# A change to a kernel

A Trainium2 kernel in raw Bass. Each change is traced through the code before it is run; then its result is given, and at the end why.

## The inputs

From the reference program:

~~~python
kernel_name = 'mk_lm_tower_d1_tok_ids1024_r4_78b3f8'
~~~

The reference program's inputs, by name, type and shape:

~~~text
x: int32 [32, 128]
L0_tok_embeddings: float32 [50257, 256]
L0_attn_Wk: float32 [256, 256]
L0_attn_bk: float32 [256]
L0_attn_Wq: float32 [256, 256]
L0_attn_bq: float32 [256]
L0_attn_Wv: float32 [256, 256]
L0_attn_bv: float32 [256]
L0_attn_Wlr: float32 [256, 1]
L0_attn_blr: float32 [1]
L0_attn_W1: float32 [256, 256]
L0_attn_b1: float32 [256]
L0_attn_W2: float32 [256, 256]
L0_attn_b2: float32 [256]
L0_ffn_q_node_w: float32 [15, 256]
L0_ffn_q_node_b: float32 [15]
L0_ffn_q_w1: float32 [16, 256, 64]
L0_ffn_q_b1: float32 [16, 64]
L0_ffn_q_w2: float32 [16, 64, 256]
L0_ffn_q_b2: float32 [16, 256]
L0_ffn_k_node_w: float32 [15, 256]
L0_ffn_k_node_b: float32 [15]
L0_ffn_k_w1: float32 [16, 256, 64]
L0_ffn_k_b1: float32 [16, 64]
L0_ffn_k_w2: float32 [16, 64, 256]
L0_ffn_k_b2: float32 [16, 256]
L0_ffn_v_node_w: float32 [15, 256]
L0_ffn_v_node_b: float32 [15]
L0_ffn_v_w1: float32 [16, 256, 64]
L0_ffn_v_b1: float32 [16, 64]
L0_ffn_v_w2: float32 [16, 64, 256]
L0_ffn_v_b2: float32 [16, 256]
~~~

## The kernel

This version passes the check below. Parts that the changes do not touch are left out, as marked.

~~~python
from contextlib import ExitStack
import numpy as np
import concourse.bass as bass
from concourse import mybir
F32 = mybir.dt.float32
BF16 = mybir.dt.bfloat16
I32 = mybir.dt.int32
ALU = mybir.AluOpType
ACT = mybir.ActivationFunctionType
AX = mybir.AxisListType
P = 128
NSEQ, SEQ, D = 32, 128, 256
NTOK = NSEQ * SEQ
NT = NTOK // P
DC = D // P
NTREE, NLEAF, NNODE, HID = 3, 16, 15, 64
NL = NTREE * NLEAF
NN = NTREE * NNODE
# ... lines 19 to 27 stand in the diff
EPS = 1e-5
LR, WD, ADAM_EPS, MAX_ALR = 0.01, 0.01, 1e-8, 0.1
ATT_SCALE = 1.0 / 16.0
R_C1, R_BK, R_BV, R_B2, R_NODE, R_END = 0, 256, 512, 769, 1025, 1025 + NN
C_B2, C_B1, C_BQ, C_BK = 0, 2, 4, 6
def pipelined(eng, n, body, lead=0, lag=3, unroll=U, first=0):
    first, turns = max(first, -(-lag // unroll)), (n - lead) // unroll
    for t in range(-lead, first * unroll):
        body(t, t % unroll, t // unroll, lambda a: 0 <= a < n)
    with eng.Fori(first, turns) as g:
        for k in range(unroll):
            body(g * unroll + k, k, g, lambda a: True)
    for t in range(turns * unroll, n + lag):
        body(t, t % unroll, t // unroll, lambda a: 0 <= a < n)
def wait_count(eng, sem, count):
    if isinstance(count, int):
        if count > 0:
            eng.wait_ge(sem, count)
    else:
        eng.wait_ge(sem, count)
def wait_apart(eng, sem, count, spare):
# ... lines 49 to 55 stand in the diff
        def sem(name):
            return ctx.enter_context(nc.semaphore(name))
        sorted_z = [nc.dram_tensor(f"sorted_z{r}", (ST * P, D), F32).ap() for r in range(NTREE)]
        sorted_o = [nc.dram_tensor(f"sorted_o{r}", (ST * P, D), F32).ap() for r in range(NTREE)]
        h_all = sb("h_all", [P, NT, D])
        big = sb("big", [P, 2, NT * D])
        qt_all = big[:, 0, :].rearrange("p (c t) -> p c t", c=DC)
        z2_all = big[:, 1, :].rearrange("p (t d) -> p t d", d=D)
        qk_all = big[:, :, :].rearrange("p s (t d) -> p s t d", d=D)
# ... lines 65 to 69 left out
        row_area = sb("row_area", [P, R_END])
# ... lines 71 to 74 left out
        spare = sb("spare", [1, 16])
        colsb = sb("colsb", [P, 8])
        newcols = sb("newcols", [P, 4])
        nodew = sb("nodew", [P, DC, NN])
        stat6 = sb("stat6", [P, U, 6])
        mv = sb("mv", [P, U, 2])
        vare = sb("vare", [P, U])
        rstd = sb("rstd", [P, U])
        mhalf = sb("mhalf", [P, U])
        alr = sb("alr", [P, U])
        nbias = sb("nbias", [P, U])
# ... lines 86 to 95 stand in the diff
        w_q = weights[:, 6 * D:8 * D].rearrange("p (c n) -> p c n", c=DC)
        w_1 = weights[:, 8 * D:10 * D].rearrange("p (c n) -> p c n", c=DC)
        w_2 = weights[:, 10 * D:12 * D].rearrange("p (c n) -> p c n", c=DC)
# ... lines 99 to 106 stand in the diff
            at[0] += n * slots
            return src[:, a:a + n * slots].rearrange("p (s n) -> p s n", s=slots)
        z_a, zt_a = cut(D, 4), cut(D, 2)
        h1_a, d_a, u1_a, s1_a, h1t_a = cut(D, 4), cut(D, 2), cut(D, 2), cut(D, 2), cut(D, 2)
        d1_a, s2_a, u2_a = cut(D, 4), cut(D, 2), cut(D, 2)
        w2tmp, d2_a, dh1_a, w1tmp = cut(D, 1), cut(D, 1), cut(D, 1), cut(D, 1)
        dp_a, da2_a, da2t_a, da1_a = cut(D, 4), cut(D, 4), cut(D, 2), cut(D, 2)
        acc_a = cut(2 * D, 1)[:, 0, :]
        assert at[0] <= 48 * D
# ... lines 116 to 128 stand in the diff
        ohsum = cut(NL // 2, 1)[:, 0, :].bitcast(BF16)
        before = cut(NL // 2, 1)[:, 0, :].bitcast(BF16)
        onehot_all = cut(NT * NL // 2, 1)[:, 0, :].bitcast(BF16).rearrange("p (t n) -> p t n", n=NL)
        rank_b = cut(TC * NL, 1)[:, 0, :].rearrange("p (t n) -> p t n", n=NL)
        place = cut(TC * NL, 1)[:, 0, :].rearrange("p (t n) -> p t n", n=NL)
        rows_b = cut(3 * NL, 1)[:, 0, :]
# ... lines 135 to 151 stand in the diff
        p_e, pt_e = cut(P, U, esc), cut(P, 2, esc)
        mx_e, nm_e, sum_e, rec_e = cut(1, 4, esc), cut(1, 4, esc), cut(1, 4, esc), cut(1, 4, esc)
        ps = ctx.enter_context(nc.psum_tensor("ps", [P, 8, 512], F32))
# ... lines 155 to 183 left out
        gsb_ready, gb_ps, gbrow_ready, gw1_ps = sem("gsb_ready"), sem("gb_ps"), sem("gbrow_ready"), sem("gw1_ps")
        chained, upd_ready = sem("chained"), sem("upd_ready")
# ... lines 186 to 191 stand in the diff
        ohsum_ready, before_ready = sem("ohsum_ready"), sem("before_ready")
        pageconst, pageconst_ready, pages_zero = sem("pageconst"), sem("pageconst_ready"), sem("pages_zero")
# ... lines 194 to 196 left out
        off_ready, had_ready, rows_ps, rows_kept = sem("off_ready"), sem("had_ready"), sem("rows_ps"), sem("rows_kept")
        inew_ready = sem("inew_ready")
# ... lines 199 to 210 stand in the diff
        qk_ready = [sem(f"qk_ready{k}") for k in range(U)]
        qkt_ps, qkt_ready, att_ps = sem("qkt_ps"), sem("qkt_ready"), sem("att_ps")
# ... lines 213 to 238 stand in the diff
        @block.sync
        def _(sp):
            sp.dma_start(xidx[:, :], x_t).then_inc(x_ready, 16)
            for dst, src in ((w_kt, chunked(wk_t)), (w_1, chunked(w1)), (colsb[:, :], cols), (rowsf[:, :], rows)):
# ... lines 243 to 249 stand in the diff
            sp.wait_ge(zf_ready, 1)
            for r in range(NTREE):
                fill = sorted_z[r].rearrange("(a p b) d -> a p (b d)", p=P, b=NL * HID // D)
# ... lines 253 to 310 stand in the diff
                    load_qk(t, k)
                s = t - E_LAG
                if ok(s):
                    sk = (k - E_LAG) % U
                    wait_count(sp, out_ready, s + 1)
                    sp.dma_start(out_v[:, bass.ds(s, 1), :], o_e[:, sk:sk + 1, :]).then_inc(out_stored[sk], 16)
            E_LAG = 8
            pipelined(sp, NT, e_body, lag=E_LAG)
            for k in range(U):
                sp.wait_ge(out_stored[k], 16 * (NT // U))
        @block.gpsimd
        def _(pool):
# ... lines 323 to 337 left out
            pool.affine_select(out=ident[:, :], in_=ident[:, :], compare_op=ALU.not_equal, fill=1.0, base=0,
                               pattern=[[-1, P]], channel_multiplier=1).then_inc(const_ready, 1)
            pool.affine_select(out=tri[:, :], in_=onesb[:, :], compare_op=ALU.is_gt, fill=0.0, base=0,
                               pattern=[[1, P]], channel_multiplier=-1).then_inc(const_ready, 1)
            pool.memset(mhalf[:, :], -0.5).then_inc(const_ready, 1)
            pool.affine_select(out=split[:, :], in_=split[:, :], compare_op=ALU.is_ge, fill=0.0, base=-1,
                               pattern=[[-1, 2]], channel_multiplier=1).then_inc(const_ready, 1)
# ... lines 345 to 350 left out
            pool.memset(zeros, 0.0).then_inc(zf_ready, 1)
            def a_body(t, k, g, ok):
# ... lines 353 to 355 left out
                if ok(t):
                    wait_count(pool, u1_ready, t + 1)
                    wait_count(pool, d1_ready, t)
                    pool.tensor_tensor(w1tmp[:, 0, :], s1_a[:, k % 2, :], u1_a[:, k % 2, :], ALU.mult).then_inc(wt1_ready, 1)
# ... lines 360 to 363 left out
                    pool.tensor_tensor(d1_a[:, k, :], s1_a[:, k % 2, :], w1tmp[:, 0, :], ALU.add).then_inc(d1_ready, 1)
# ... lines 365 to 368 left out
                if ok(t - 1):
# ... lines 370 to 372 left out
                    pool.tensor_tensor(acc_a[:, 0:D], acc_a[:, 0:D], da2_a[:, ak, :], ALU.add).then_inc(sum2_done, 1)
                if ok(t - 2):
# ... lines 375 to 377 left out
                    pool.tensor_tensor(acc_a[:, D:2 * D], acc_a[:, D:2 * D], da1_a[:, ak, :], ALU.add).then_inc(sum1_done, 1)
            pool.wait_ge(acc_zero, 1)
            pipelined(pool, NT, a_body, lead=1 + U, first=2)
            def const(ins):
                counted[0] += 1
                ins.then_inc(pageconst, 1)
                pool.wait_ge(pageconst, counted[0])
            counted = [0]
            pool.wait_ge(upd_ready, 2)
            const(pool.memset(tri48, 0.0))
            const(pool.memset(same48, 0.0))
            const(pool.memset(same48[:, 0:NL], 1.0))
            view = same48[:, 0:NL].rearrange("p (r l) -> p r l", r=NTREE)
            const(pool.affine_select(out=view, in_=view, compare_op=ALU.is_ge, fill=0.0, base=0,
                                     pattern=[[-NLEAF, NTREE], [0, NLEAF]], channel_multiplier=1))
            const(pool.affine_select(out=view, in_=view, compare_op=ALU.is_ge, fill=0.0, base=NLEAF - 1,
                                     pattern=[[NLEAF, NTREE], [0, NLEAF]], channel_multiplier=-1))
# ... lines 395 to 403 stand in the diff
                    return rows_b[:, i * NL:(i + 1) * NL].unsqueeze(1).to_broadcast([P, TC, NL])
                pool.wait_ge(inew_ready, b + 1)
                steps = ((row(2), ALU.mult), (row(0), ALU.add), (rank_b, ALU.add),
                         (onehot_all[:, b * TC:(b + 1) * TC, :], ALU.mult))
# ... lines 408 to 410 left out
            def scatter(r, b):
                for t in range(b * TC, (b + 1) * TC):
                    pool.indirect_dma_start(out=sorted_z[r], out_offset=bass.IndirectOffsetOnAxis(ap=sloti[:, t, r:r + 1], axis=0),
                                            in_=z2_all[:, t, :], in_offset=None).then_inc(z_scattered[r], 16)
# ... lines 415 to 425 left out
            for r in range(1, NTREE):
                for b in range(NCH):
                    scatter(r, b)
# ... lines 429 to 444 stand in the diff
                                            ).then_inc(done, 16)
        @block.scalar
        def _(act):
            act.wait_ge(first_ready, 16 * FIRST_LOADS)
            for j in range(3):
                act.copy(bk3[:, :, j], colsb[:, C_BK:C_BK + 2]).then_inc(bk3_ready, 1)
            act.wait_ge(setup_ps, 1)
            act.copy(w_ak[:, :, 0:D], ps_misc.rearrange("p (c n) -> p c n", c=DC)).then_inc(ak_ready, 1)
            def a_body(t, k, g, ok):
                s = t - 2
                if ok(s):
                    wait_count(act, da2t_ps, s + 1)
                    wait_count(act, dh1_ps, s - 1)
                    act.copy(da2t_a[:, k % 2, :], ps_turn).then_inc(da2t_ready, 1)
                s = t - 1
                if ok(s):
                    wait_count(act, h1t_ps, s + 1)
                    wait_count(act, a2_ps, s - 1)
                    act.copy(h1t_a[:, (k - 1) % 2, :], ps_turn).then_inc(h1t_ready, 1)
# ... lines 464 to 467 left out
                if ok(s):
                    wait_count(act, zt_ps, s + 1)
                    wait_count(act, proj_ps, s - 1)
                    act.copy(zt_a[:, (k + 1) % 2, :], ps_turn).then_inc(zt_ready, 1)
                if ok(t):
# ... lines 473 to 477 left out
                    for c in range(DC):
                        act.activation(qt_all[:, c, bass.ds(t * P, P)], ps_qt[:, c * P:(c + 1) * P], ACT.Identity,
                                       bias=colsb[:, C_BQ + c:C_BQ + c + 1]).then_inc(qt_ready, 1)
            pipelined(act, NT, a_body, lead=1)
            act.wait_ge(grad_ps, NT)
            act.wait_ge(z_ready, NT)
            act.copy(g1_sb, ps_g1.rearrange("p (c n) -> p c n", c=DC)).then_inc(gsb_ready, 1)
            act.wait_ge(gb_ps, 1)
            act.copy(gb1_row, ps[0:1, 1, 0:D]).then_inc(gbrow_ready, 1)
            def b_body(c, k, g, ok):
                if ok(c + 1):
                    for j in range(DC):
                        wait_count(act, a1q_ps, (c + 1) * DC + j + 1)
                        wait_count(act, h1q_ready, (c + 1) * DC)
                        act.activation(uq_b[:, j, :], ps[:, j, :], ACT.Silu,
                                       bias=newcols[:, C_B1 + j:C_B1 + j + 1]).then_inc(uq_ready, 1)
# ... lines 494 to 499 left out
                if ok(c - 3):
                    wait_count(act, rank_ps, c - 2)
                    wait_count(act, place_ready, 4 * (c - 3))
                    act.copy(rank_b, ps_rank).then_inc(rank_kept, 1)
                if ok(c):
                    for j in range(DC):
                        wait_count(act, a2q_ps, c * DC + j + 1)
                        wait_count(act, ret_ps, c)
                        act.activation(ret_b[:, j, :], ps[:, 2 + j, :], ACT.Silu,
                                       bias=newcols[:, C_B2 + j:C_B2 + j + 1]).then_inc(uq2_ready, 1)
                if ok(c - 1):
# ... lines 511 to 513 left out
                    for j in range(TC):
                        act.activation(z2_b[:, j, :], h_all[:, bass.ds((c - 1) * TC + j, 1), :].rearrange("p o d -> p (o d)"),
                                       ACT.Identity, bias=nbias[:, j:j + 1], scale=rstd[:, j:j + 1]).then_inc(z2_ready, 1)
                if ok(c - 3):
                    wait_count(act, rows_ps, c - 2)
                    act.copy(rows_b, ps_rows).then_inc(rows_kept, 1)
                if ok(c - 1):
                    wait_count(act, z2_ready, TC * c)
                    act.copy(z2_all[:, bass.ds((c - 1) * TC, TC), :], z2_b[:, :, :]).then_inc(z2_kept, 1)
# ... lines 523 to 546 stand in the diff
                    wait_count(act, qkt_ps, t + 1)
                    wait_count(act, att_ps, t - 1)
                    act.copy(qkt_e[:, k % 2, :], ps[:, k % 2, :]).then_inc(qkt_ready, 1)
# ... lines 550 to 559 left out
        def _(dve):
# ... lines 561 to 574 left out
            dve.tensor_scalar(vare[:, :], mv[:, :, 1], EPS, None, ALU.add).then_inc(var_done, 1)
            def split_rows(a, b):
                row, part, rem = rowsf[:, a:b], scr[0:3, 8 * D + a:8 * D + b].bitcast(BF16)[:, 0:b - a], scr[0:3, 16 * D + a:16 * D + b]
# ... lines 578 to 582 left out
            dve.wait_ge(first_ready, 16 * FIRST_LOADS)
# ... lines 584 to 589 left out
            def a_body(t, k, g, ok):
                k2, km1, km2 = k % 2, (k - 1) % U, (k - 2) % U
                s = t + 1
                if ok(s):
# ... lines 594 to 596 left out
                    dve.tensor_scalar(z_a[:, sk, :], tile_of_h(s), mv[:, sk, 0:1], rstd[:, sk:sk + 1],
                                      ALU.subtract, ALU.mult).then_inc(z_ready, 1)
                    if ok(s + U):
                        wait_count(dve, z_ready, s + 1)
                        wait_apart(dve, emb_ready[sk], (g + (k + 1) // U + 2) * 16, spare[:, sk:sk + 1])
                        dve.bn_stats(stat6[:, sk, :], tile_of_h(s + U)).then_inc(stat_done, 1)
                        wait_apart(dve, stat_done, s + U + 1, spare[:, 4:5])
                        dve.bn_aggr(mv[:, sk, :], stat6[:, sk, :]).then_inc(aggr_done, 1)
                        wait_count(dve, aggr_done, s + U + 1)
                        dve.tensor_scalar(vare[:, sk:sk + 1], mv[:, sk, 1:2], EPS, None, ALU.add).then_inc(var_done, 1)
                s = t - 2
                if ok(s):
                    wait_count(dve, dh1_ps, s + 1)
                    dve.tensor_tensor(dh1_a[:, 0, :], ps_dh1, dp_a[:, km2, :], ALU.add).then_inc(dh1_ready, 1)
# ... lines 611 to 614 left out
                    dve.tensor_tensor(da1_a[:, km2 % 2, :], dh1_a[:, 0, :], d1_a[:, km2, :], ALU.mult).then_inc(da1_ready, 1)
                s = t - 1
                if ok(s):
                    j = km1 % 2
                    wait_count(dve, s2_ready, s + 1)
                    dve.tensor_tensor(u2_a[:, j, :], ps_a2, s2_a[:, j, :], ALU.mult).then_inc(u2_ready, 1)
                    wait_count(dve, u2_ready, s + 1)
                    dve.scalar_tensor_tensor(out=w2tmp[:, 0, :], in0=s2_a[:, j, :], scalar=-1.0, in1=u2_a[:, j, :],
                                             op0=ALU.add, op1=ALU.mult).then_inc(wt2_ready, 1)
# ... lines 624 to 655 left out
            half = "p (c n) -> p c n"
# ... lines 657 to 710 left out
            def slots(b):
# ... lines 712 to 715 left out
                dve.tensor_copy(sloti[:, bass.ds(b * TC, TC), :], slotf).then_inc(slot_ready, 1)
            def ret_add(c, j):
                wait_count(dve, uq2_ready, DC * c + j + 1)
                dve.tensor_tensor(ret_b[:, j, :], ret_b[:, j, :], h1q_b[:, j, :], ALU.add).then_inc(ret_ready, 1)
            def b_body(c, k, g, ok):
                if ok(c):
                    for j in range(DC):
# ... lines 723 to 725 left out
                        dve.tensor_tensor(h1q_b[:, j, :], uq_b[:, j, :], qt_all[:, j, bass.ds(c * CH, CH)], ALU.add
                                          ).then_inc(h1q_ready, 1)
                drain = isinstance(c, int) and c >= NCH
                sooner = drain and c > NCH + 1
# ... lines 730 to 737 left out
                if ok(c - 1):
                    b = c - 1
                    wait_count(dve, z2_ready, TC * b)
# ... lines 741 to 745 left out
                    wait_apart(dve, h2_ready, 2 * (b + 1), spare[:, 5:6])
                    for j in range(TC):
                        dve.bn_stats(stat6[:, j, :], tile_of_h(b * TC + j)).then_inc(stat2_done, 1)
                    wait_apart(dve, stat2_done, TC * (b + 1), spare[:, 6:7])
                    for j in range(TC):
                        dve.bn_aggr(mv[:, j, :], stat6[:, j, :]).then_inc(aggr2_done, 1)
                    wait_count(dve, aggr2_done, TC * (b + 1))
                    dve.tensor_scalar(vare[:, :], mv[:, :, 1], EPS, None, ALU.add).then_inc(var2_done, 1)
# ... lines 754 to 759 left out
                if ok(c - 1):
                    wait_count(dve, rstd2_done, c)
                    dve.scalar_tensor_tensor(out=nbias[:, :], in0=mv[:, :, 0], scalar=-1.0, in1=rstd[:, :],
                                             op0=ALU.mult, op1=ALU.mult).then_inc(nbias_ready, 1)
                if ok(c):
                    ret_add(c, 1)
                if ok(c - 2):
# ... lines 767 to 782 left out
                    level(oh.rearrange("p t (r l) -> p (t r) l", r=NTREE), l3[:, :, :], 8).then_inc(oh_ready, 1)
                    wait_apart(dve, oh_ready, b + 1, spare[:, 8:9])
                    wait_apart(dve, before_ready, b, spare[:, 9:10])
                    with nc.allow_low_precision(reason="counts up to 32 are exact in bfloat16"):
                        dve.tensor_reduce(ohsum, oh.rearrange("p t n -> p n t"), AX.X, ALU.add
                                          ).then_inc(ohsum_ready, 1)
                if drain and c > NCH and ok(c - 3):
                    in_new_page(c - 3)
                    if c == NCH + 2:
                        slots(c - 3)
# ... lines 793 to 821 stand in the diff
                    sk = (k - 1) % U
                    wait_count(dve, att_ps, s + 1)
# ... lines 824 to 826 left out
                    dve.tensor_scalar(nm_e[:, sk, :], mx_e[:, sk, :], -ATT_SCALE, None, ALU.mult).then_inc(nm_ready, 1)
# ... lines 828 to 834 left out
                if ok(s):
# ... lines 836 to 841 left out
                    dve.scalar_tensor_tensor(out=o_e[:, sk:sk + 1, :], in0=ps[:, 6 + sk % 2:7 + sk % 2, 0:D],
                                             scalar=rec_e[:, sk, :], in1=h_all[:, bass.ds(s, 1), :],
                                             op0=ALU.mult, op1=ALU.add).then_inc(out_ready, 1)
            pipelined(dve, NT, e_body, lag=4, first=2)
        @block.tensor
        def _(pe):
            def product(dst, lhs, rhs, last=None, start=True, skip=False):
                for c in range(DC):
                    m = pe.matmul(dst, lhs(c), rhs(c), start=start and c == 0, stop=c == DC - 1 if last is None else last,
                                  skip_group_check=skip)
                return m
            def turn(dst, src, n=DC, step=P):
                for c in range(n):
                    m = pe.transpose(dst[:, c * P:(c + 1) * P], src[:, c * step:(c + 1) * step], ident[:, :])
                return m
            pe.wait_ge(first_ready, 16 * FIRST_LOADS)
# ... lines 858 to 862 left out
            product(ps[0:3, 0, 0:D], lambda c: bk3[:, c, :], lambda c: w_1[:, c, :]).then_inc(setup_ps, 1)
# ... lines 864 to 867 left out
            pe.wait_ge(w_ready, 16 * WLOADS)
            def add_row(dst, col, n):
                return pe.matmul(dst, onesb[0:3, :], rowsb[:, col:col + n], start=False, stop=True)
            def a_body(t, k, g, ok):
# ... lines 872 to 874 left out
                if ok(s):
                    wait_count(pe, da2_ready, s + 1)
                    turn(ps_turn, da2_a[:, (k - 2) % U, :]).then_inc(da2t_ps, 1)
# ... lines 878 to 887 left out
                if ok(s):
                    wait_count(pe, h1_ready, s + 1)
                    wait_count(pe, da2t_ready, s)
                    turn(ps_turn, h1_a[:, (k - 1) % U, :]).then_inc(h1t_ps, 1)
                s = t - 2
                if ok(s):
# ... lines 894 to 896 left out
                    product(ps_dh1, lambda c: da2t_a[:, sk, c * P:(c + 1) * P], lambda c: w_2t[:, c, :]).then_inc(dh1_ps, 1)
# ... lines 898 to 930 left out
            for m in range(DC):
                dst = ps[:, 0, m * D:(m + 1) * D]
# ... lines 933 to 935 left out
            pe.wait_ge(upd_ready, 1)
            def b_body(c, k, g, ok):
                if ok(c + 1):
                    wait_count(pe, uq_ready, DC * (c + 1))
                    for j in range(DC):
                        product(ps[:, j, :], lambda i: w_1[:, i, j * P:(j + 1) * P],
                                lambda i: qt_all[:, i, bass.ds((c + 1) * CH, CH)]).then_inc(a1q_ps, 1)
                if ok(c - 2):
                    b = c - 2
                    wait_count(pe, z2_ready, TC * (b + 1))
                    wait_count(pe, uq2_ready, DC * (min(c, NCH) if isinstance(c, int) else c))
# ... lines 947 to 965 left out
                if ok(c):
                    wait_count(pe, h1q_ready, DC * (c + 1))
                    if isinstance(c, int) and c == 0:
                        pe.wait_ge(upd_ready, 2)
# ... lines 970 to 974 left out
                if ok(c - 2):
# ... lines 976 to 980 left out
                    for j in range(TC):
                        dst = ps[:, 6, j * NL:j * NL + NN]
# ... lines 983 to 990 left out
            def ranks(b):
# ... lines 992 to 1000 left out
                for j in range(TC - 1):
                    pe.matmul(ps[:, 7, (j + 1) * NL:n], onesb[:, :],
                              onehot_all[:, bass.ds(b * TC + j, 1), :].to_broadcast([P, TC - 1 - j, NL]), start=False, stop=j == TC - 2)
                pe.matmul(ps_cnt, before, onesb[:, 0:1], start=True, stop=False)
                pe.matmul(ps_cnt, ohsum, onesb[:, 0:1], start=False, stop=True).then_inc(rank_ps, 1)
            pipelined(pe, NCH, b_body, lead=1, lag=3, unroll=1, first=4)
            pe.wait_ge(owner_ready, NCH)
            pe.wait_ge(rows_kept, NCH)
# ... lines 1009 to 1042 stand in the diff
                    wait_count(pe, qkt_ready, t - 1)
                    turn(ps[:, k % 2, :], qk_e[:, k, :], n=2 * DC).then_inc(qkt_ps, 1)
                s = t - 3
# ... lines 1046 to 1049 left out
                    pe.transpose(ps[:, 4 + j, 0:P], p_e[:, (k - 3) % U, :], ident[:, :]).then_inc(pt_ps, 1)
                s = t - 1
                if ok(s):
# ... lines 1053 to 1060 stand in the diff
                    wait_count(pe, v_gathered[sk], (g + (k - 4) // U + 1) * 16)
                    wait_count(pe, pt_ready, s + 1)
                    wait_count(pe, out_ready, s - 1)
                    pe.matmul(ps[:, 6 + sk % 2, 0:D], pt_e[:, sk % 2, :],
                              v_all[:, bass.ds(s, 1), :].rearrange("p o d -> p (o d)"), start=True, stop=True).then_inc(pv_ps, 1)
            pipelined(pe, NT, e_body, lag=4, first=2)
def kernel(**inputs):
    import concourse.bacc as bacc
    from concourse.bass_utils import run_bass_kernel_spmd
    a = {n: np.asarray(v) for n, v in inputs.items()}
    at = {n[len("L0_attn_"):]: v for n, v in a.items() if n.startswith("L0_attn_")}
# ... lines 1072 to 1078 stand in the diff
        "wk": at["Wk"], "wk_t": at["Wk"].T, "wq": at["Wq"], "wv": np.concatenate([at["Wv"], at["Wlr"]], 1),
        "w1": at["W1"], "w2": at["W2"], "w2_t": at["W2"].T,
# ... lines 1081 to 1089 stand in the diff
    args = [nc.dram_tensor(n, v.shape, mybir.dt.from_np(v.dtype), kind="ExternalInput").ap() for n, v in arrays.items()]
    args.append(nc.dram_tensor("out", (NSEQ, SEQ, D), F32, kind="ExternalOutput").ap())
    tower(nc, *args)
    r = run_bass_kernel_spmd(nc, [arrays], core_ids=[0])
    return r.results[0]["out"]
~~~

## The check

Each version is built for the chip and then run in the instruction-level simulator with its race detector on. The run must end, and the outputs must be finite and agree with the reference within bounds. A version can fail by a data race, a semaphore race, a deadlock, NaN or inf, wrong values, a read of memory that it has not written, or a refusal by the build. The simulator fills memory that was never written with NaN and refuses most reads of bytes that still belong to an earlier tile.

## Change 1, to the kernel above

~~~diff
--- before.py
+++ after.py
@@ -19,9 +19,13 @@
 ST = 48
 NS = NTREE * ST
 U = 4
-UD = 16
+SEG = HID * 2 + 1
+TSEG = NLEAF * SEG
+PAIRS = NS // 2
+TP = ST // 2
 SD = 8
 DS = SD // 2
+WS = 3
 TC = 4
 CH = TC * P
 NCH = NTOK // CH
@@ -49,7 +53,7 @@
     wait_count(eng, sem, count)
     if not isinstance(count, int):
         eng.memset(spare, 0.0)
-def tower(nc, x_t, emb, wk, wk_t, wq, wv, w1, w2, w2_t, rows, cols, node_w, ffn_w1, ffn_b1, ffn_w2, out):
+def tower(nc, x_t, emb, wk, wk_t, wq, wv, w1, w2, w2_t, rows, cols, node_w, ffn_w1, ffn_w2a, ffn_w2b, ffn_b2, ffn_b2v, out):
     with ExitStack() as ctx:
         def sb(name, shape, dt=F32):
             return ctx.enter_context(nc.sbuf_tensor(name, shape, dt))
@@ -86,10 +90,10 @@
         sloti = sb("sloti", [P, NT, NTREE], I32)
         page_i = sb("page_i", [NL, 2], I32)
         leafmap = sb("leafmap", [1, NS], I32)
-        w1_tab = sb("w1_tab", [P, DC, NL * HID])
-        zeros = w1_tab[:, 0, :]
-        esc = w1_tab[:, :, :].rearrange("p c n -> p (c n)")
-        b1_tab = sb("b1_tab", [HID, NL])
+        tab = sb("tab", [P, 3 * NL * SEG])
+        tab3 = tab[:, :].rearrange("p (s m) -> p s m", s=3)
+        esc = tab[:, 0:NL * SEG]
+        zeros = tab[:, 0:NL * HID]
         weights = sb("weights", [P, 16 * D])
         w_ak = weights[:, 0:4 * D].rearrange("p (c n) -> p c n", c=DC)
         w_v = sb("w_v", [P, DC, D + 1])
@@ -99,8 +103,10 @@
         w_2t = weights[:, 12 * D:14 * D].rearrange("p (c n) -> p c n", c=DC)
         w_kt = weights[:, 14 * D:16 * D].rearrange("p (c n) -> p c n", c=DC)
         bk3 = sb("bk3", [P, DC, 3])
-        scr = sb("scr", [P, 48 * D])
-        w2_tab = scr[0:HID + 1, :]
+        scr = tab[:, NL * SEG:3 * NL * SEG]
+        w2a_tab, w2b_tab = scr[:, 0:NL * SEG], scr[:, NL * SEG:2 * NL * SEG]
+        b2_01 = big[:, 0, :]
+        b2_2 = scr.rearrange("p (s m) -> p s m", s=2)[:, :, 0:TSEG]
         at = [0]
         def cut(n, slots, src=scr):
             a = at[0]
@@ -116,13 +122,16 @@
         g1_sb = z_a[:, 0:2, :]
         gb1_row = d_a[0:1, 0, :]
         den_u = h1_a[:, 0:2, :]
-        rec_u = h1_a[:, 2:4, :]
+        rec_u = z_a[:, 2:4, :]
         gb_sb = u1_a[:, 0, 0:4]
         gbd = u1_a[:, 0, 4:8]
         gbr = u1_a[:, 0, 8:12]
-        at[0] = NLEAF * D
+        at[0] = TSEG
         uq_b, h1q_b, ret_b = cut(CH, 2), cut(CH, 2), cut(CH, 2)
-        z2_b, z2t_b = cut(D, TC), cut(D, TC)
+        z2_b = cut(D, TC)
+        assert at[0] <= NL * SEG
+        at[0] = NL * SEG + TSEG
+        z2t_b = cut(D, TC)
         branch = cut(TC * NN, 1)[:, 0, :].bitcast(BF16).rearrange("p (g n e) -> p g n e", n=NNODE, e=2)
         l2 = cut(TC * NTREE * 2, 1)[:, 0, :].bitcast(BF16).rearrange("p (g n) -> p g n", n=4)
         l3 = cut(TC * NTREE * 4, 1)[:, 0, :].bitcast(BF16).rearrange("p (g n) -> p g n", n=8)
@@ -135,17 +144,17 @@
         slotf = cut(TC * NTREE, 1)[:, 0, :].rearrange("p (t r) -> p t r", r=NTREE)
         same48, tri48 = (cut(P, 1)[0:NL, 0, :] for _ in range(2))
         eye128 = cut(NL, 1)[0:NL, 0, :]
-        leaf_no, leaf_row = cut(1, 1)[0:NL, 0, :], cut(NTREE, 1)[0:NL, 0, :]
+        leaf_no, leaf_row = (cut(NTREE, 1)[0:NL, 0, :] for _ in range(2))
         jdx, ended, owner = (cut(ST, 1)[0:NL, 0, :] for _ in range(3))
         diag = cut(3 * NL, 1)[0:NL, 0, :].rearrange("p (i n) -> p i n", n=NL)
         pg = cut(9, 1)[0:NL, 0, :]
         pg_off, pg_had, pg_move, pg_has, pg_new, pg_start, pg_offn, pg_end, pg_any = (pg[:, i:i + 1] for i in range(9))
-        assert at[0] <= 48 * D
+        assert at[0] <= 2 * NL * SEG
         at[0] = 0
         z_d, o_d = cut(D, SD, weights), cut(D, SD, weights)
-        zt_d = w_v[:, :, 0:D]
-        w1_d, ht_d = sb("w1_d", [P, U, DC * HID]), row_area[:, 0:U * P].rearrange("p (s n) -> p s n", s=U)
-        b1_d, w2_d = sb("b1_d", [HID, U]), sb("w2_d", [HID + 1, SD, D])
+        zt_d = row_area[:, 0:4 * D].rearrange("p (s n) -> p s n", s=2)
+        ht_d = w_v[:, :, :].rearrange("p c n -> p (c n)")[:, 0:4 * P].rearrange("p (s n) -> p s n", s=4)
+        w_d = sb("w_d", [P, 2 * WS, 3 * SEG])
         at[0] = 0
         qk_e, qkt_e = cut(2 * D, U, esc), cut(2 * D, 2, esc)
         v_all, o_e = scr[:, 0:NT * D].rearrange("p (t d) -> p t d", d=D), cut(D, U, esc)
@@ -186,6 +195,7 @@
         a1q_ps, uq_ready, h1q_ready, a2q_ps = sem("a1q_ps"), sem("uq_ready"), sem("h1q_ready"), sem("a2q_ps")
         uq2_ready, ret_ready, ret_ps, h2_ready = sem("uq2_ready"), sem("ret_ready"), sem("ret_ps"), sem("h2_ready")
         stat2_done, aggr2_done, var2_done, rstd2_done = sem("stat2_done"), sem("aggr2_done"), sem("var2_done"), sem("rstd2_done")
+        b2_ready, b2v_ready = sem("b2_ready"), sem("b2v_ready")
         z2_ready, z2_kept, z2t_ps, z2t_ready = sem("z2_ready"), sem("z2_kept"), sem("z2t_ps"), sem("z2t_ready")
         score_ps, branch_ready, l2_ready, l3_ready = sem("score_ps"), sem("branch_ready"), sem("l2_ready"), sem("l3_ready")
         oh_ready, rank_ps, rank_kept = sem("oh_ready"), sem("rank_ps"), sem("rank_kept")
@@ -199,12 +209,12 @@
         place_ready, slotf_ready, slot_ready = sem("place_ready"), sem("slotf_ready"), sem("slot_ready")
         nbias_ready, owner_ps, map_ready = sem("nbias_ready"), sem("owner_ps"), sem("map_ready")
         z_scattered = [sem(f"z_scattered{r}") for r in range(NTREE)]
-        w1tab_ready, w2tab_ready = sem("w1tab_ready"), sem("w2tab_ready")
-        ht_one = sem("ht_one")
+        w1tab_ready = sem("w1tab_ready")
+        w2tab_ready = [sem(f"w2tab_ready{r}") for r in range(NTREE)]
         zs_ready = [sem(f"zs_ready{k}") for k in range(U)]
-        w1_ready, b1_ready, w2_ready = sem("w1_ready"), sem("b1_ready"), sem("w2_ready")
+        wd_ready = sem("wd_ready")
         zst_ps, zst_ready, hid_ps, hid_ready = sem("zst_ps"), sem("zst_ready"), sem("hid_ps"), sem("hid_ready")
-        o_ps, o_ready = sem("o_ps"), [sem("o_ready_even"), sem("o_ready_odd")]
+        o_ps, o_ready = sem("o_ps"), sem("o_ready")
         o_stored = [sem(f"o_stored{k}") for k in range(U)]
         q_gathered, k_gathered = sem("q_gathered"), sem("k_gathered")
         v_gathered = [sem(f"v_gathered{k}") for k in range(U)]
@@ -213,26 +223,14 @@
         mx_ready, nm_ready, p_ready, pt_ps = sem("mx_ready"), sem("nm_ready"), sem("p_ready"), sem("pt_ps")
         pt_ready, pv_ps, rec_ready, out_ready = sem("pt_ready"), sem("pv_ps"), sem("rec_ready"), sem("out_ready")
         out_stored = [sem(f"out_stored{k}") for k in range(U)]
-        FIRST_LOADS, WLOADS = 4, 7
+        FIRST_LOADS, WLOADS = 4, 6
         ZFILL = NS * P * D // (P * NL * HID)
         out_v = out.rearrange("s t d -> t s d")
         def chunked(w):
             return w.rearrange("(c p) n -> p c n", p=P)
-        held = {}
-        def leaf_of(t, k):
-            if isinstance(t, int):
-                return nc.vector.value_load(leafmap[0:1, t:t + 1], min_val=0, max_val=NL - 1)
-            if k % U == 0:
-                held[0] = nc.values_load_multi_w_load_instructions(
-                    leafmap[0:1, bass.ds(t, U)], engines=(mybir.EngineType.DVE,), min_val=0, max_val=NL - 1)[1]
-            return held[0][k % U]
-        def rounds(g, k):
-            return g * (UD // SD) + k // SD
-        def o_out(eng, copy, s, k, g):
-            sk = (k - 3) % SD
-            wait_count(eng, o_ps, s + 1)
-            wait_count(eng, o_stored[sk // 2], rounds(g, k - 3) * 16)
-            copy(o_d[:, sk, :], ps[:, 6 + sk % 2, 0:D]).then_inc(o_ready[sk % 2], 1)
+        def leaves_of(i):
+            return nc.values_load_multi_w_load_instructions(
+                leafmap[0:1, 2 * i:2 * i + 4], engines=(mybir.EngineType.DVE,), min_val=0, max_val=NLEAF - 1)[1]
         def stats_upto(t):
             return max(t - U + 2, 1) if isinstance(t, int) else t - U + 2
         block = ctx.enter_context(nc.Block())
@@ -243,7 +241,7 @@
                 sp.dma_start(dst, src).then_inc(first_ready, 16)
             for dst, src in ((w_ak[:, :, D:2 * D], chunked(wk)),
                              (w_v[:, :, :], chunked(wv)), (w_q, chunked(wq)), (w_2, chunked(w2)), (w_2t, chunked(w2_t)),
-                             (nodew[:, :, :], chunked(node_w)), (b1_tab[:, :], ffn_b1)):
+                             (nodew[:, :, :], chunked(node_w))):
                 sp.dma_start(dst, src).then_inc(w_ready, 16)
             for k in range(U):
                 sp.wait_ge(emb_ready[k], 16 * NT // U)
@@ -253,58 +251,58 @@
                 for a in range(ZFILL // NTREE):
                     sp.dma_start(fill[a], zeros).then_inc(z_filled, 16)
             sp.wait_ge(z_filled, 16 * ZFILL)
-            sp.dma_start(w1_tab[:, :, :], chunked(ffn_w1)).then_inc(w1tab_ready, 16)
+            sp.dma_start(esc, ffn_w1).then_inc(w1tab_ready, 16)
             sp.wait_ge(upd_ready, 2)
-            def load_w2(a, b):
-                sp.dma_start(w2_tab[:, a * D:b * D], ffn_w2[:, a * D:b * D]).then_inc(w2tab_ready, 16)
-            load_w2(0, NLEAF)
+            def load_w2(r):
+                a, b = r * TSEG, (r + 1) * TSEG
+                sp.dma_start(w2a_tab[:, a:b], ffn_w2a[:, a:b]).then_inc(w2tab_ready[r], 16)
+                sp.dma_start(w2b_tab[:, a:b], ffn_w2b[:, a:b]).then_inc(w2tab_ready[r], 16)
+            load_w2(0)
+            sp.wait_ge(a1q_ps, DC * NCH)
+            sp.wait_ge(h1q_ready, DC * NCH)
+            sp.dma_start(b2_01, ffn_b2.to_broadcast([P, 2 * NLEAF * D])).then_inc(b2_ready, 16)
             def load_qk(t, k):
                 sp.dma_start(qk_e[:, k, :].rearrange("p (s o d) -> p s o d", s=2, o=1),
                              qk_all[:, :, bass.ds(t, 1), :]).then_inc(qk_ready[k], 16)
             def first_qk():
                 sp.wait_ge(q_gathered, 16 * NT)
                 sp.wait_ge(k_gathered, 16 * NT)
-                sp.wait_ge(w1_ready, NS)
+                sp.wait_ge(wd_ready, NS)
                 for t in range(U):
                     load_qk(t, t)
             LAG = 5
-            def load(r, i, j):
-                if r > 0 or not isinstance(i, int) or i >= DS:
-                    sp.wait_ge(zst_ps, r * ST + 2 * (i - DS + 1))
+            def load(i):
+                r, n, j = i // TP, i % TP, i % DS
+                if i >= DS:
+                    sp.wait_ge(zst_ps, i - DS + 1)
                 sp.dma_start(z_d[:, 2 * j:2 * j + 2, :],
-                             sorted_z[r][bass.ds(i * 2 * P, 2 * P), :].rearrange("(s p) d -> p s d", p=P)
+                             sorted_z[r][n * 2 * P:(n + 1) * 2 * P, :].rearrange("(s p) d -> p s d", p=P)
                              ).then_inc(zs_ready[j], 16)
-            def store(r, i, j):
-                for odd in range(2):
-                    sp.wait_ge(o_ready[odd], r * ST // 2 + i + 1)
-                sp.dma_start(sorted_o[r][bass.ds(i * 2 * P, 2 * P), :].rearrange("(s p) d -> p s d", p=P),
+            def store(i):
+                r, n, j = i // TP, i % TP, i % DS
+                sp.wait_ge(o_ready, 2 * (i + 1))
+                sp.dma_start(sorted_o[r][n * 2 * P:(n + 1) * 2 * P, :].rearrange("(s p) d -> p s d", p=P),
                              o_d[:, 2 * j:2 * j + 2, :]).then_inc(o_stored[j], 16)
             sp.wait_ge(map_ready, 1)
             sp.wait_ge(slot_ready, NCH)
             sp.wait_ge(z2_kept, NCH)
-            sp.wait_ge(w2tab_ready, 16)
-            for r in range(NTREE):
-                sp.wait_ge(z_scattered[r], 16 * NT)
-                if r > 0:
-                    sp.wait_ge(w2tab_ready, 16 * (1 + DS))
-                for i in range(2 * DS):
-                    load(r, i, i % DS)
-                    if r == 0 and i >= DS:
-                        part = (NTREE - 1) * NLEAF // DS
-                        load_w2(NLEAF + (i - DS) * part, NLEAF + (i - DS + 1) * part)
-                    s = i - LAG
-                    if s >= 0:
-                        store(r, s, s % DS)
-                    elif r > 0:
-                        store(r - 1, ST // 2 + s, s % DS)
-                with sp.Fori(2, ST // SD) as g:
-                    for j in range(DS):
-                        load(r, g * DS + j, j)
-                        store(r, g * DS + j - LAG, (j - LAG) % DS)
-            for s in range(ST // 2 - LAG, ST // 2):
-                if s == ST // 2 - 2:
-                    first_qk()
-                store(NTREE - 1, s, s % DS)
+            for i in range(PAIRS + LAG):
+                if i < PAIRS:
+                    if i % TP == 0:
+                        sp.wait_ge(z_scattered[i // TP], 16 * NT)
+                    load(i)
+                if i == DS:
+                    load_w2(1)
+                if i == 2 * DS:
+                    load_w2(2)
+                if i == TP + DS:
+                    sp.wait_ge(wd_ready, ST)
+                    sp.dma_start(b2_2, ffn_b2v.to_broadcast([P, 2 * TSEG]).rearrange("p (s m) -> p s m", s=2)
+                                 ).then_inc(b2v_ready, 16)
+                if i >= LAG:
+                    if i - LAG == PAIRS - 2:
+                        first_qk()
+                    store(i - LAG)
             def e_body(t, k, g, ok):
                 if ok(t) and not (isinstance(t, int) and t < U):
                     wait_count(sp, qkt_ps, t - U + 1)
@@ -395,9 +393,9 @@
             const(pool.affine_select(out=tri48[:, 0:NL], in_=same48[:, 0:NL], compare_op=ALU.is_gt, fill=0.0, base=0,
                                      pattern=[[1, NL]], channel_multiplier=-1))
             const(pool.tensor_scalar(eye128, ident[0:NL, 0:NL], float(P), None, ALU.mult))
-            const(pool.iota(leaf_no, [[0, 1]], base=0, channel_multiplier=1, allow_small_or_imprecise_dtypes=True))
+            const(pool.iota(leaf_no, [[-NLEAF, NTREE]], base=0, channel_multiplier=1, allow_small_or_imprecise_dtypes=True))
             const(pool.iota(jdx, [[1, ST]], base=0, channel_multiplier=0, allow_small_or_imprecise_dtypes=True))
-            const(pool.tensor_tensor(leaf_row, view[:, :, 0], leaf_no.to_broadcast([NL, NTREE]), ALU.mult))
+            const(pool.tensor_tensor(leaf_row, view[:, :, 0], leaf_no, ALU.mult))
             pool.memset(spare[:, 7:8], 0.0).then_inc(pageconst_ready, 1)
             def places(b):
                 def row(i):
@@ -429,16 +427,16 @@
             for r in range(NTREE):
                 for k in range(U):
                     pool.wait_ge(o_stored[k], 16 * (r + 1) * ST // SD)
-                if r == 1:
+                if r == 0:
                     for i in range(NTREE):
                         pool.wait_ge(z_scattered[i], 16 * NT)
                 if r == 2:
-                    pool.wait_ge(w2_ready, NS)
+                    pool.wait_ge(wd_ready, NS)
                 for t in range(NT):
                     k = t % U
                     if r == 2 and t >= U:
                         pool.wait_ge(v_gathered[k], 16 * (t // U))
-                    dst = qk_all[:, r, t, :] if r < 2 else v_all[:, t, :]
+                    dst = qk_all[:, 1 - r, t, :] if r < 2 else v_all[:, t, :]
                     done = (q_gathered, k_gathered, v_gathered[k])[r]
                     pool.indirect_dma_start(out=dst, out_offset=None, in_=sorted_o[r],
                                             in_offset=bass.IndirectOffsetOnAxis(ap=sloti[:, t, r:r + 1], axis=0)
@@ -523,24 +521,22 @@
             act.wait_ge(upd_ready, 1)
             pipelined(act, NCH, b_body, lead=1, lag=3, unroll=1, first=4)
             act.wait_ge(map_ready, 1)
-            def d_body(t, k, g, ok):
-                if ok(t):
-                    wait_count(act, zst_ps, t + 1)
-                    wait_count(act, hid_ps, t - 1)
-                    act.copy(zt_d[:, k % 2, :], ps[:, k % 2, 0:D]).then_inc(zst_ready, 1)
+            for t in range(PAIRS + 1):
+                if t < PAIRS:
+                    act.wait_ge(zst_ps, t + 1)
+                    if t >= 2:
+                        act.wait_ge(hid_ps, t - 1)
+                    act.copy(zt_d[:, t % 2, :], ps[:, t % 2, :]).then_inc(zst_ready, 1)
                 s = t - 1
-                if ok(s):
-                    sk = (k - 1) % U
-                    wait_count(act, o_ps, s - U + 1)
-                    wait_count(act, b1_ready, s + 1)
-                    wait_count(act, hid_ps, s + 1)
-                    act.activation(ht_d[0:HID, sk, :], ps[0:HID, 2 + sk % 2, 0:P], ACT.Relu,
-                                   bias=b1_d[:, sk:sk + 1]).then_inc(hid_ready, 1)
-                s = t - 3
-                if k % 2 == 0 and ok(s):
-                    o_out(act, act.copy, s, k, g)
-            pipelined(act, NS, d_body, unroll=UD)
-            act.wait_ge(w1_ready, NS)
+                if s >= 0:
+                    act.wait_ge(hid_ps, s + 1)
+                    if s >= 4:
+                        act.wait_ge(o_ps, s - 3)
+                    for h in range(2):
+                        half = slice(h * HID, (h + 1) * HID)
+                        act.activation(ht_d[half, s % 4, :], ps[half, 2 + s % 2, 0:P], ACT.Relu,
+                                       bias=w_d[half, 2 * (s % WS) + h, 2 * HID:2 * HID + 1]).then_inc(hid_ready, 1)
+            act.wait_ge(wd_ready, NS)
             act.activation(exp_dry[:, :], newcols[:, 0:1], ACT.Exp)
             def e_body(t, k, g, ok):
                 if ok(t):
@@ -793,29 +789,39 @@
             pipelined(dve, NCH, b_body, lag=4, unroll=1, first=5)
             dve.wait_ge(owner_ps, 1)
             dve.tensor_copy(leafmap[:, :], ps[0:1, 7, 0:NS]).then_inc(map_ready, 1)
-            dve.wait_ge(upd_ready, 2)
-            dve.memset(ht_d[HID:HID + 1, :, :], 1.0).then_inc(ht_one, 1)
             dve.wait_ge(w1tab_ready, 16)
-            dve.wait_ge(w2tab_ready, 16)
-            dve.wait_ge(map_ready, 1)
-            LEAD = 2
-            def d_body(t, k, g, ok):
-                s = t + LEAD
-                if ok(s):
-                    leaf, j = leaf_of(s, k), (k + LEAD) % SD
-                    if j % 2 == 0 and not (isinstance(s, int) and s < ST):
-                        wait_apart(dve, zs_ready[j // 2], (rounds(g, k + LEAD) + 1) * 16, spare[:, 10 + j // 2:11 + j // 2])
-                    wait_count(dve, hid_ps, s - U + 1)
-                    dve.tensor_copy(w1_d[:, j % U, :].rearrange("p (c n) -> p c n", c=DC),
-                                    w1_tab[:, :, bass.ds(leaf * HID, HID)]).then_inc(w1_ready, 1)
-                    wait_count(dve, hid_ready, s - U + 1)
-                    dve.tensor_copy(b1_d[:, j % U:j % U + 1], b1_tab[:, bass.ds(leaf, 1)]).then_inc(b1_ready, 1)
-                    wait_count(dve, o_ps, s - SD + 1)
-                    dve.tensor_copy(w2_d[:, j, :], w2_tab[:, bass.ds(leaf * D, D)]).then_inc(w2_ready, 1)
-                s = t - 3
-                if k % 2 == 1 and ok(s):
-                    o_out(dve, dve.tensor_copy, s, k, g)
-            pipelined(dve, NS, d_body, lead=LEAD, unroll=UD)
+            leaf = {}
+            for t in range(-1, PAIRS + 2):
+                s = t - 2
+                if s >= 0:
+                    r, j = s // TP, s % DS
+                    if s == 0:
+                        dve.wait_ge(b2_ready, 16)
+                    if s == 2 * TP:
+                        dve.wait_ge(b2v_ready, 16)
+                    dve.wait_ge(o_ps, s + 1)
+                    if s >= DS:
+                        dve.wait_ge(o_stored[j], 16 * (s // DS))
+                    for h in range(2):
+                        n = leaf[2 * s + h]
+                        if r < 2:
+                            dve.tensor_tensor(o_d[:, 2 * j + h, :], ps[:, 4 + 2 * h + s % 2, 0:D],
+                                              b2_01[:, bass.ds(r * NLEAF * D + n * D, D)], ALU.add).then_inc(o_ready, 1)
+                        else:
+                            dve.tensor_tensor(o_d[:, 2 * j + h, :].rearrange("p (e n) -> p e n", e=2),
+                                              ps[:, 4 + 2 * h + s % 2, 0:D].rearrange("p (e n) -> p e n", e=2),
+                                              b2_2[:, :, bass.ds(n * SEG, P)], ALU.add).then_inc(o_ready, 1)
+                s = t + 1
+                if s < PAIRS:
+                    if s % 2 == 0:
+                        leaf.update(zip(range(2 * s, 2 * s + 4), leaves_of(s)))
+                    if s % TP == 0:
+                        dve.wait_ge(w2tab_ready[s // TP], 32)
+                    if s >= WS:
+                        dve.wait_ge(o_ps, s - WS + 1)
+                    for h in range(2):
+                        dve.tensor_copy(w_d[:, 2 * (s % WS) + h, :].rearrange("p (s m) -> p s m", s=3),
+                                        tab3[:, :, bass.ds(s // TP * TSEG + leaf[2 * s + h] * SEG, SEG)]).then_inc(wd_ready, 1)
             def e_body(t, k, g, ok):
                 s = t - 1
                 if ok(s):
@@ -1009,34 +1015,38 @@
             for r in range(NTREE):
                 m = pe.matmul(ps[0:1, 7, r * ST:(r + 1) * ST], leaf_row[:, r:r + 1], owner, start=True, stop=True)
             m.then_inc(owner_ps, 1)
-            pe.wait_ge(w2tab_ready, 16)
             pe.wait_ge(map_ready, 1)
-            pe.wait_ge(ht_one, 1)
-            def d_body(t, k, g, ok):
-                if ok(t):
-                    if k % 2 == 0:
-                        wait_count(pe, zs_ready[k % SD // 2], (rounds(g, k) + 1) * 16)
-                    wait_count(pe, zst_ready, t - 1)
-                    turn(ps[:, k % 2, 0:D], z_d[:, k % SD, :]).then_inc(zst_ps, 1)
+            for t in range(PAIRS + 2):
+                if t < PAIRS:
+                    pe.wait_ge(zs_ready[t % DS], 16 * (t // DS + 1))
+                    if t >= 2:
+                        pe.wait_ge(zst_ready, t - 1)
+                    turn(ps[:, t % 2, :], z_d[:, 2 * (t % DS):2 * (t % DS) + 2, :].rearrange("p s d -> p (s d)"), n=4
+                         ).then_inc(zst_ps, 1)
+                s = t - 2
+                if s >= 0:
+                    pe.wait_ge(hid_ready, 2 * (s + 1))
+                    if s >= 2:
+                        pe.wait_ge(o_ready, 2 * (s - 1))
+                    for h in range(2):
+                        half = slice(h * HID, (h + 1) * HID)
+                        m = pe.matmul(ps[:, 4 + 2 * h + s % 2, 0:D], ht_d[half, s % 4, :],
+                                      w_d[half, 2 * (s % WS) + h, SEG:SEG + D], start=True, stop=True)
+                    m.then_inc(o_ps, 1)
                 s = t - 1
-                if ok(s):
-                    sk = (k - 1) % U
-                    wait_count(pe, zst_ready, s + 1)
-                    wait_count(pe, w1_ready, s + 1)
-                    wait_count(pe, hid_ready, s - 1)
-                    product(ps[0:HID, 2 + sk % 2, 0:P], lambda c: w1_d[:, sk, c * HID:(c + 1) * HID],
-                            lambda c: zt_d[:, sk % 2, c * P:(c + 1) * P]).then_inc(hid_ps, 1)
-                s = t - 3
-                if ok(s):
-                    sk = (k - 3) % U
-                    wait_count(pe, hid_ready, s + 1)
-                    wait_count(pe, w2_ready, s + 1)
-                    wait_count(pe, o_ready[sk % 2], g * (UD // 2) + (k - 3) // 2 if not isinstance(t, int) else s // 2)
-                    pe.matmul(ps[:, 6 + sk % 2, 0:D], ht_d[0:HID + 1, sk, :], w2_d[:, (k - 3) % SD, :],
-                              start=True, stop=True).then_inc(o_ps, 1)
-            pipelined(pe, NS, d_body, unroll=UD)
-            for j in range(2):
-                pe.wait_ge(o_ready[j], NS // 2)
+                if 0 <= s < PAIRS:
+                    pe.wait_ge(zst_ready, s + 1)
+                    pe.wait_ge(wd_ready, 2 * (s + 1))
+                    if s >= 2:
+                        pe.wait_ge(hid_ready, 2 * (s - 1))
+                    for c in range(DC):
+                        for h in range(2):
+                            m = pe.matmul(ps[h * HID:(h + 1) * HID, 2 + s % 2, 0:P],
+                                          w_d[:, 2 * (s % WS) + h, c * HID:(c + 1) * HID],
+                                          zt_d[:, s % 2, (2 * h + c) * P:(2 * h + c + 1) * P],
+                                          start=c == 0, stop=c == DC - 1)
+                    m.then_inc(hid_ps, 1)
+            pe.wait_ge(o_ready, NS)
             def e_body(t, k, g, ok):
                 if ok(t):
                     wait_count(pe, qk_ready[k], (g + 1) * 16)
@@ -1053,8 +1063,8 @@
                     j = (k - 1) % 2
                     wait_count(pe, qkt_ready, s + 1)
                     wait_count(pe, p_ready, s - 1)
-                    product(ps[:, 2 + j, 0:P], lambda c: qkt_e[:, j, c * P:(c + 1) * P],
-                            lambda c: qkt_e[:, j, D + c * P:D + (c + 1) * P]).then_inc(att_ps, 1)
+                    product(ps[:, 2 + j, 0:P], lambda c: qkt_e[:, j, D + c * P:D + (c + 1) * P],
+                            lambda c: qkt_e[:, j, c * P:(c + 1) * P]).then_inc(att_ps, 1)
                 s = t - 4
                 if ok(s):
                     sk = (k - 4) % U
@@ -1072,7 +1082,14 @@
     trees = [{n[len(f"L0_ffn_{r}_"):]: v for n, v in a.items() if n.startswith(f"L0_ffn_{r}_")} for r in "qkv"]
     row = np.concatenate([at["b1"], at["bk"], at["bv"], at["blr"], at["b2"]] + [t["node_b"] for t in trees])
     col = [at[n].reshape(DC, P).T for n in ("b2", "b1", "bq", "bk")]
-    w2b2 = [np.concatenate([t["w2"].transpose(1, 0, 2), t["b2"][None]], 0).reshape(HID + 1, NLEAF * D) for t in trees]
+    w1 = np.concatenate([t["w1"] for t in trees], 0).reshape(NL, DC, P, HID).transpose(2, 0, 1, 3).reshape(P, NL, DC * HID)
+    b1 = np.concatenate([t["b1"] for t in trees], 0).T[:, :, None]
+    w2 = np.concatenate([t["w2"] for t in trees], 0).transpose(1, 0, 2)
+    w2 = np.concatenate([w2, np.zeros((HID, NL, 2 * SEG - D), np.float32)], 2)
+    w2 = np.concatenate([w2, w2], 0)
+    b2 = np.concatenate([t["b2"] for t in trees], 0)
+    b2v = np.zeros((2, NLEAF, SEG), np.float32)
+    b2v[:, :, 0:P] = trees[2]["b2"].reshape(NLEAF, 2, P).transpose(1, 0, 2)
     arrays = {
         "x_t": a["x"].T,
         "emb": a["L0_tok_embeddings"],
@@ -1081,9 +1098,11 @@
         "rows": np.stack([row, row, row]),
         "cols": np.concatenate(col, 1),
         "node_w": np.concatenate([t["node_w"] for t in trees], 0).T,
-        "ffn_w1": np.concatenate([t["w1"].transpose(1, 0, 2).reshape(D, NLEAF * HID) for t in trees], 1),
-        "ffn_b1": np.concatenate([t["b1"].T for t in trees], 1),
-        "ffn_w2": np.concatenate(w2b2, 1),
+        "ffn_w1": np.concatenate([w1, np.concatenate([b1, b1], 0)], 2).reshape(P, NL * SEG),
+        "ffn_w2a": w2[:, :, 0:SEG].reshape(P, NL * SEG),
+        "ffn_w2b": w2[:, :, SEG:2 * SEG].reshape(P, NL * SEG),
+        "ffn_b2": b2[0:2 * NLEAF].reshape(1, 2 * NLEAF * D),
+        "ffn_b2v": b2v.reshape(1, 2 * TSEG),
     }
     arrays = {n: np.ascontiguousarray(v) for n, v in arrays.items()}
     nc = bacc.Bacc("TRN2", target_bir_lowering=False, num_devices=1)
~~~

### Trace

1. Inventory in diff order.
 - Constants: SEG=129, TSEG=2064, PAIRS=72, TP=24, WS=3. UD is gone.
 - Signature: `ffn_b1` is folded into `ffn_w1`, and `ffn_w2a/b`, `ffn_b2`, `ffn_b2v` are new.
 - SBUF: `tab` (18576 floats) replaces `w1_tab`, `b1_tab` and `scr`. `b2_01` is `big[:,0,:]`, and `b2_2` lies in `scr`.
 - Cuts: `rec_u` moves, the b-phase cuts start at TSEG, `z2t_b` starts at 8256, and `leaf_no` becomes 3 wide.
 - D buffers: `zt_d` goes to `row_area`, `ht_d` to `w_v`, and `w_d` has six slots.
 - Semaphores: `b2_ready`, `b2v_ready`, `w2tab_ready[r]`, `wd_ready`, and a single `o_ready`. `ht_one`, `w1_ready`, `b1_ready` and `w2_ready` go.
 - SP: static load/store loop over 72 pairs. Pool: tree-local leaf numbers, q and k halves swapped.
 - ACT, DVE, PE: the D loops are rewritten on banks 0-7. E swaps the product operands. The host repacks the weights.

2. Space. Old: 12288+6144+48+512+4+2048 = 21044 floats. New: 18576+2322 = 20898. The total shrinks. Cuts: 2064+3·1024+1024 = 6160 ≤ 6192, so the new assert holds. `row_area` has 1070 columns and `zt_d` uses 1024. `w_v` has 514 and `ht_d` uses 512.

3. Host layout. `w1` becomes [P, 48, 128] and b1 adds column 128, which is `2 * HID`. `w2` is 256 columns plus 2·129−256 = 2 zeros, split at 129. In `w_d`, `SEG:SEG + D` therefore joins the two parts seamlessly. Both 64-partition halves hold the same w2 and b1. The layout agrees.

4. Leaf numbers. `iota` gives p−16r, and the mask `view[:, :, 0]` keeps 0..15 for tree r. A page without an owner gives 0. The DVE offset is `s // TP * TSEG + leaf*SEG`, largest 4128+15·129+129 = 6192, exactly the section end. The 2-tree bias offset ends at 4096+15·256+256 = 8192, the width of `b2_01`. Both stay in bounds.

5. PE/ACT handshakes. At t=0 and t=1 the transposes fill banks 0 and 1. At t=2 PE waits for `zst_ready` ≥ 1, the copy of pair 0. The hidden product of s=2 waits for `hid_ready` ≥ 2, both halves of pair 0. The second matmul of s=2 (t=4) waits for `o_ready` ≥ 2, both adds of pair 0. At t=73 it takes s=71 with `hid_ready` ≥ 144, which ACT supplies. The counts close.

6. Can PE row tiles collide? For h=0 and h=1 the contraction uses rows 0-63 and 64-127, with outputs in banks 4/5 and 6/7, never the same bank. The hidden products interleave two open groups in one bank, on partitions 0-63 and 64-127. The Trainium skill's PSUM page says `first_mm` clears only the quadrants written, so neither group clears the other.

7. Is bank 4 still in use from the b phase at its first D write? That write needs `hid_ready` ≥ 2, made by ACT after its b loop, and PE also waits for `map_ready`, made by DVE after its own b loop. Those lines order it.

8. `w_d` reuse: s=3 waits for `o_ps` ≥ 1. PE reached that after `hid_ready` ≥ 2, so ACT's bias read of slot 0 is finished too. The `z_d` reload at i=4 waits for `zst_ps` ≥ 1. `o_d` at s=4 waits for `o_stored[0]` ≥ 16.

9. Table overwrites. `b2_01` lands over `qt_all` after `a1q_ps` ≥ 16 and `h1q_ready` ≥ 16, the full counts of both readers. `b2_2` covers tree 0's w2 after `wd_ready` ≥ 48, which is 24 pairs of tree 0. The gather for r=1 overwrites `b2_01` once each `o_stored` is 192, after 48 pairs. The gather for r=0 goes into `z2_all` after all scatters. All are ordered.

10. DVE entry to D: waits that went away. The removed block held `upd_ready`, the old `w2tab_ready`, and `dve.wait_ge(map_ready, 1)`. What remains is:
 - `dve.tensor_copy(leafmap[:, :], ps[0:1, 7, 0:NS]).then_inc(map_ready, 1)`
 - `dve.wait_ge(w1tab_ready, 16)`
 - the loop from t=−1, where s=t−2=−3 is skipped and s=t+1=0 passes `s % 2 == 0`, so `leaves_of(0)` loads `leafmap[0:1, 0:4]` into DVE registers.

 Does another wait stand between the copy and this load? `w1tab_ready` comes from SP's `esc` load, issued after `z_filled` and independent of the leaf map. The `w2tab_ready[0]` wait comes after the load in program order, and its DMAs are issued after `upd_ready`. Neither follows the copy.

11. Does being on one engine order them? The PSUM page separates instructions dispatched to the datapath from those run on the sequencer, which waits only for dispatch of earlier ones. The VectorE page adds that the drain does not make a same-engine read-after-write safe. The load takes its values from SBUF while the 144-element copy from bank 7 may still be in flight. The kernel waits for such pairs elsewhere, for example `wait_count(dve, aggr_done, s + U + 1)`, and the removed `map_ready` wait guarded this very pair. ACT, PE and SP keep their waits, but those do not hold DVE back.

12. Later loads: `leaves_of(2)` at t=1 also has no `map_ready` wait. DVE waits on `o_ps` only from t=2 (s=0), and that does follow `map_ready` through PE. So the loads at t=−1 and t=1 are uncovered. Inside `values_load_multi_w_load_instructions` an own wait is conceivable, but it is not printed.

13. E phase: q now sits in half 1. The product takes `D + c*P` as the left operand and `c*P` as the right, so scores stay q·k.

14. Weighing. Layout, counts and overwrites hold. The unordered pair is the DVE write of `leafmap` against the first register loads of it, present on every schedule because no semaphore links them. Stale values could follow, but the detector should meet the conflicting access first. The forecast is a data race on `leafmap`, short of certain only because the load helper's internals are unseen.

Verdict before the run: it fails with a data race (chance of passing: 17 in 100).

### Result

The version read memory that it had not written, or went out of bounds.

~~~text
RuntimeError: Attempt to read data for sbuf tensor leafmap (id: 30) accessed memory that's uninitialized
~~~

## Trying a fix

Steps 10 to 12 name it: the `leafmap` of the message is what `leaves_of(0)` and `leaves_of(2)` load without following the copy that signals `map_ready`. One `map_ready` wait on DVE, ahead of the first load, has to return and covers every later load too.

~~~diff
--- before.py
+++ after.py
@@ -791,4 +791,5 @@
             dve.tensor_copy(leafmap[:, :], ps[0:1, 7, 0:NS]).then_inc(map_ready, 1)
             dve.wait_ge(w1tab_ready, 16)
+            dve.wait_ge(map_ready, 1)
             leaf = {}
             for t in range(-1, PAIRS + 2):
~~~

The copy writes all 144 elements before it raises `map_ready`, so every later load reads written values. No cycle arises: the copy needs only `owner_ps`, which PE raises before its own `map_ready` wait. No count or space changes. The remaining risk is a fault hidden behind the stop, mainly the scratch from TSEG on, where `uq_b` overlays `gb_sb` while left-out update lines may still use it; the other printed handshakes recount correctly. Chance of passing: 88 in 100.

The patched version passed the check.

The run confirms that the `map_ready` wait suffices for the check; it does not show which load was refused, and the patched version was not run on a chip. The wait cures the fault, because the copy raises that semaphore itself. It gives up no part of the change: the load is the next thing the block does, and it needs the copy. The pass also shows no fault reported for the overlay of `uq_b` on `gb_sb`.

## Why change 1 failed

The deciding rule comes from the Trainium skill. Its PSUM page says that the sequencer waits only for dispatch of earlier engine instructions, and that an increment attached to the producing instruction fires on completion. Before the change, the removed `map_ready` wait protected these lines. A chip is exposed too: a stale leaf number could select a wrong leaf's weights and bias. That outcome was not run.

The trace in hindsight. Steps 10 to 12 reached the real pair and the missing wait. Step 14 went wrong: "the detector should meet the conflicting access first". It assumed, without checking, that a race report comes before the check for unwritten memory. In the printed code the copy is the one printed writer of `leafmap`, so an early load finds bytes never written.

Step 12 also left open that the load helper might wait by itself. The refused read shows that nothing in it held the load back.

The other counts recheck: 20898 floats against 21044, 6160 within 6192, 8192 for `b2_01`, 144 for `hid_ready`. The trace named no second fault, and the patched version passed without one showing.

To carry over. When a rewrite drops a wait between an engine's write and a register load of the same bytes on that engine, check for another wait on the write's completion. If that write is the buffer's first and the load runs before it, expect an uninitialized read rather than a race report.
